# A change to a kernel

A Trainium2 kernel in Tile for eight cores. Each change is traced through the code before it is run; then its result is given, and at the end why.

## The inputs

From the reference program:

~~~python
kernel_name = 'mk_sandwich_d1_jaxref_r8_ac9704'
~~~

The reference program's inputs, by name, type and shape, before any split over the cores:

~~~text
L0_attn_x: bfloat16 [16, 512, 128]
L0_attn_Wq: bfloat16 [128, 512]
L0_attn_Wk: bfloat16 [128, 512]
L0_attn_Wv: bfloat16 [128, 512]
L0_attn_Wo: bfloat16 [512, 128]
L0_ffn_w1_w: bfloat16 [512, 128]
L0_ffn_w1_s: bfloat16 [512]
L0_ffn_w2_w: bfloat16 [512, 128]
L0_ffn_w2_s: bfloat16 [512]
L0_ffn_h1_w: bfloat16 [512, 512]
L0_ffn_h1_s: bfloat16 [512]
L0_ffn_h2_w: bfloat16 [512, 512]
L0_ffn_h2_s: bfloat16 [512]
L0_ffn_w3_w: bfloat16 [128, 512]
L0_ffn_w3_s: bfloat16 [128]
~~~

## The kernel

This version passes the check below.

~~~python
import numpy as np
import ml_dtypes
import concourse.bass as bass
import concourse.tile as tile
from concourse import mybir
BF = mybir.dt.bfloat16
F = mybir.dt.float32
AF = mybir.ActivationFunctionType
OP = mybir.AluOpType
GAMMA = 0.99
EPS = 1e-5
ACT_P = (
    (("As", 0), ("Ms", 0), ("A2", 0), ("Ms", 1)),
)
NB = 2
T = 512
def input_shard_spec():
    return {"L0_attn_x": (("core_a", "core_b", "hbm"), None, None)}
def _tables():
    p = np.arange(128)
    j = np.arange(4)
    eps2 = EPS * GAMMA ** (-2.0 * (2 * p[:, None] + 256 * (j // 2)[None, :] + (j % 2)[None, :]))
    ginv = GAMMA ** (-1.0 * (p[:, None] + 128 * j[None, :]))
    gt = np.broadcast_to(GAMMA ** np.arange(T)[None, :], (128, T))
    return np.ascontiguousarray(np.concatenate([eps2, ginv, gt], axis=1).astype(np.float32))
def kernel(tc, ins, outs):
    nc = tc.nc
    out = outs[0]
    x = ins["L0_attn_x"]
    tab_d = nc.inline_tensor(_tables(), name="ktab")
    from contextlib import ExitStack
    with ExitStack() as es:
        cp = es.enter_context(tc.sbuf_pool(name="const", bufs=1))
        wp = es.enter_context(tc.sbuf_pool(name="work", bufs=2))
        pp = es.enter_context(tc.psum_pool(name="pp", bufs=2))
        def sc_pair():
            return pp.tile([128, 1024], F, name="sc")
        def gn_bank(dt=F):
            return pp.tile([128, 512 if dt == F else 1024], dt, name="gn" if dt == F else "gnb", tag="gn", bufs=4)
        xn = cp.tile([128, NB, 2, 2, 128], BF, name="xn")
        tab = cp.tile([128, 8 + T], F, name="tab")
        wqkv = cp.tile([128, 3, 512], BF, name="wqkv")
        Wo = cp.tile([128, 4, 128], BF, name="Wo")
        xv = x.rearrange("b (h p j) d -> p b h j d", h=2, j=2)
        nc.sync.dma_start(out=xn[:, 0], in_=xv[:, 0])
        nc.scalar.dma_start(out=wqkv[:, 0], in_=ins["L0_attn_Wq"][:, :])
        nc.sync.dma_start(out=wqkv[:, 1], in_=ins["L0_attn_Wk"][:, :])
        nc.sync.dma_start(out=wqkv[:, 2], in_=ins["L0_attn_Wv"][:, :])
        nc.sync.dma_start(out=tab[:], in_=tab_d[:])
        nc.sync.dma_start(out=xn[:, 1], in_=xv[:, 1])
        raw = {}
        for n, ko, ki in (("w1", 4, 1), ("w2", 4, 1), ("h1", 4, 4), ("h2", 4, 4), ("w3", 1, 4)):
            w = cp.tile([128, ko, ki * 128], BF, name="raw_" + n)
            nc.sync.dma_start(out=w[:], in_=ins[f"L0_ffn_{n}_w"].rearrange("(k p) i -> p k i", p=128))
            sv = cp.tile([128, ko], BF, name="s_" + n)
            nc.sync.dma_start(out=sv[:], in_=ins[f"L0_ffn_{n}_s"].rearrange("(k p) -> p k", p=128))
            raw[n] = (w, sv, ko, ki)
        nc.sync.dma_start(out=Wo[:], in_=ins["L0_attn_Wo"].rearrange("(g p) d -> p g d", p=128))
        eps2 = tab[:, 0:4]
        ginv = tab[:, 4:8]
        gt = tab[:, 8:8 + T]
        eps1 = cp.tile([128, 4], F, name="eps1")
        nc.vector.memset(eps1[:], EPS)
        mhalf = cp.tile([128, 4], F, name="mhalf")
        nc.vector.memset(mhalf[:], -0.5)
        warm = cp.tile([128, 4], F, name="warm")
        nc.gpsimd.tensor_tensor(warm[:], eps1[:], mhalf[:], op=OP.pow)
        zero = cp.tile([128, 512], BF, name="zero")
        nc.vector.memset(zero[:], 0.0)
        ident = cp.tile([128, 128], BF, name="ident")
        m_le = cp.tile([128, 128], BF, name="m_le")
        m_lt = cp.tile([128, 128], BF, name="m_lt")
        m_bd = cp.tile([128, 128], BF, name="m_bd")
        for m in (ident, m_le, m_lt, m_bd):
            nc.vector.memset(m[:], 1.0)
        tri = dict(pattern=[[1, 128]], fill=0.0, base=0, channel_multiplier=-1)
        bd3 = m_bd[:].rearrange("p (b r) -> p b r", r=32)
        def build_ident():
            nc.gpsimd.affine_select(ident[:], ident[:], compare_op=OP.is_equal, **tri)
            nc.gpsimd.affine_select(m_le[:], m_le[:], compare_op=OP.is_ge, **tri)
        def build_masks():
            nc.gpsimd.affine_select(m_lt[:], m_lt[:], compare_op=OP.is_gt, **tri)
            nc.gpsimd.affine_select(bd3, bd3, pattern=[[-32, 4], [0, 32]], compare_op=OP.is_ge, fill=0.0, base=0, channel_multiplier=1)
            nc.gpsimd.affine_select(bd3, bd3, pattern=[[32, 4], [0, 32]], compare_op=OP.is_ge, fill=0.0, base=31, channel_multiplier=-1)
        wT = {}
        def prep_scale(n, k0, k1):
            w, sv, ko, ki = raw[n]
            for k in range(k0, k1):
                if n == "w2":
                    nc.vector.tensor_scalar(w[:, k], w[:, k], sv[:, k:k + 1], 0.5, op0=OP.mult, op1=OP.mult)
                else:
                    nc.vector.tensor_scalar(w[:, k], w[:, k], sv[:, k:k + 1], None, op0=OP.mult)
        def prep_tr(n, i0, per, eng):
            w, sv, ko, ki = raw[n]
            if n not in wT:
                wT[n] = cp.tile([128, ki, ko * 128], BF, name="T_" + n)
            ps = gn_bank(BF)
            for i in range(i0, i0 + per):
                for k in range(ko):
                    c = ((i - i0) * ko + k) * 128
                    nc.tensor.transpose(ps[:, c:c + 128], w[:, k, i * 128:(i + 1) * 128], ident[:])
            dst = wT[n][:, i0:i0 + per].rearrange("p a b -> p (a b)")
            if eng:
                nc.vector.tensor_copy(dst, ps[:, 0:512])
            else:
                nc.scalar.copy(dst, ps[:, 0:512])
        def all_prep():
            prep_scale("w1", 0, 4)
            prep_scale("w2", 0, 4)
            yield
            prep_tr("w1", 0, 1, 1)
            prep_scale("w3", 0, 1)
            yield
            prep_tr("w2", 0, 1, 0)
            prep_scale("h1", 0, 2)
            yield
            prep_tr("w3", 0, 4, 1)
            prep_scale("h1", 2, 4)
            yield
            for i in range(4):
                prep_tr("h1", i, 1, i % 2)
                prep_scale("h2", i, i + 1)
                yield
            for i in range(4):
                prep_tr("h2", i, 1, i % 2)
                yield
        def rstd_of(mv, eps_ap, name):
            r = wp.tile([128, 2], F, name=name)
            nc.gpsimd.tensor_tensor(r[:], mv[:, :, 1], eps_ap, op=OP.add)
            nc.gpsimd.tensor_tensor(r[:], r[:], mhalf[:, 0:2], op=OP.pow)
            return r
        def stats(src2, name):
            st = wp.tile([128, 2, 6], F, name=name + "_st")
            mv = wp.tile([128, 2, 2], F, name=name + "_mv")
            for j in range(2):
                nc.vector.bn_stats(st[:, j], src2[:, j])
            for j in range(2):
                nc.vector.bn_aggr(mv[:, j], st[:, j])
            return mv
        def normed(dst, src2, mv, r):
            for j in range(2):
                nc.vector.tensor_scalar(dst[:, j], src2[:, j], mv[:, j, 0:1], r[:, j:j + 1], op0=OP.subtract, op1=OP.mult)
        def norm_steps(src2, name, dst_view, gap):
            mv = stats(src2, name)
            r = rstd_of(mv, eps1[:, 0:2], name + "_r")
            for _ in range(gap):
                yield
            xh = wp.tile([128, 2, 128], BF, name=name + "_xh")
            normed(xh, src2, mv, r)
            if gap > 1:
                yield
            ps = gn_bank(BF)
            for j in range(2):
                nc.tensor.transpose(ps[:, j * 128:(j + 1) * 128], xh[:, j], ident[:])
            if gap:
                yield
            nc.vector.tensor_copy(dst_view, ps[:, 0:256].rearrange("d (j p) -> d j p", j=2))
        class Unit:
            def __init__(self, idx, b, h, gp, xT, oT, prev):
                self.b, self.h, self.gp, self.oT, self.prev = b, h, gp, oT, prev
                self.xT = xT[:, 256 * h:256 * h + 256]
                self.acts = ACT_P[idx % len(ACT_P)]
                self.gc = [slice((2 * gp + gl) * 128, (2 * gp + gl + 1) * 128) for gl in range(2)]
            def pT(self):
                out = []
                for w in range(2):
                    ps = gn_bank()
                    for gl in range(2):
                        nc.tensor.matmul(ps[:, gl * 256:(gl + 1) * 256], wqkv[:, w, self.gc[gl]], self.xT, start=True, stop=True, skip_group_check=True)
                    t = wp.tile([128, 512], BF, name="qk"[w] + "T", bufs=4)
                    nc.scalar.copy(t[:], ps[:])
                    out.append(t)
                self.qT, self.kT = out
            def pN(self):
                gb = ginv[:, 2 * self.h:2 * self.h + 2].unsqueeze(2).broadcast_to([128, 2, 256])
                cols = slice(self.gp * 256, self.gp * 256 + 256)
                out = []
                for w in (1, 2, 0):
                    ps = gn_bank()
                    for i in range(2):
                        nc.tensor.matmul(ps[:, i * 256:(i + 1) * 256], self.xT[:, i * 128:(i + 1) * 128], wqkv[:, w, cols], start=True, stop=True, skip_group_check=True)
                    t = wp.tile([128, 2, 256], BF, name="qkv"[w] + "n", bufs=5)
                    pv = ps[:].rearrange("p (i d) -> p i d", i=2)
                    if w == 2:
                        nc.vector.tensor_tensor(t[:], pv, gb, op=OP.mult)
                    else:
                        nc.scalar.copy(t[:], pv)
                    if w == 1:
                        self.kw = wp.tile([128, 2, 256], BF, name="kw", bufs=5)
                        nc.gpsimd.tensor_tensor(self.kw[:], t[:], gb, op=OP.mult)
                    out.append(t)
                self.kn, self.vn, self.qn = out
            def state_mm(self, ps, src, names, i, first):
                for z, (lh, rh) in enumerate(names):
                    L, R = getattr(src, lh), getattr(src, rh)
                    for gl in range(2):
                        c = slice(gl * 128, (gl + 1) * 128)
                        o = (2 * z + gl) * 128
                        nc.tensor.matmul(ps[:, o:o + 128], L[:, i, c], R[:, i, c],
                                         start=(first and z == 0 and gl == 0), stop=True, skip_group_check=True)
            def state_evac(self, dst, ps, nz):
                nc.vector.tensor_tensor(dst, ps[:, 0:nz * 256].rearrange("p (z d) -> p z d", d=128),
                                        m_bd[:].unsqueeze(1).broadcast_to([128, 2 * nz, 128]), op=OP.mult)
            def state_a(self, names, tag):
                nz = len(names)
                ps = gn_bank()
                t = wp.tile([128, 2, 2 * nz, 128], BF, name=tag)
                if self.h == 1:
                    for i in range(2):
                        self.state_mm(ps, self.prev, names, i, i == 0)
                    self.state_evac(t[:, 0], ps, nz)
                return ps, t, names
            def state_b(self, part):
                ps, t, names = part
                self.state_mm(ps, self, names, 0, self.h == 0)
                self.state_evac(t[:, 1], ps, len(names))
                return t
            def scores(self, lT, rT, strict, nm, bufs):
                t = wp.tile([128, 4, 4, 128], BF, name=nm, bufs=bufs)
                for hp in range(2):
                    ps = sc_pair()
                    for s in range(4):
                        for h in (2 * hp, 2 * hp + 1):
                            c = (h % 2) * 512 + s * 128
                            nc.tensor.matmul(ps[:, c:c + 128],
                                             lT[32 * h:32 * h + 32, s * 128:(s + 1) * 128],
                                             rT[32 * h:32 * h + 32, s * 128:(s + 1) * 128],
                                             start=True, stop=True, skip_group_check=True)
                    bv = ps[:].rearrange("p (s t) -> p s t", t=128)
                    tv = t[:, 2 * hp:2 * hp + 2].rearrange("p h s t -> p (h s) t")
                    if (nm, hp) in self.acts:
                        nc.scalar.copy(tv, bv)
                        nc.gpsimd.affine_select(tv, tv, pattern=[[0, 8], [1, 128]],
                                                compare_op=OP.is_gt if strict else OP.is_ge,
                                                fill=0.0, base=0, channel_multiplier=-1)
                    else:
                        nc.vector.tensor_tensor(tv, bv, (m_lt if strict else m_le)[:].unsqueeze(1).broadcast_to([128, 8, 128]), op=OP.mult)
                return t
            def intra(self, bank, lh, mat):
                for s in range(4):
                    gl, il = s // 2, s % 2
                    for h in range(4):
                        c0 = gl * 128 + h * 32
                        nc.tensor.matmul(bank[32 * h:32 * h + 32, s * 128:(s + 1) * 128], lh[:, il, c0:c0 + 32], mat[:, h, s],
                                         start=False, stop=True, skip_group_check=True)
            def inter_slots(self):
                return [(gl, il, slice((2 * gl + il) * 128, (2 * gl + il + 1) * 128)) for il in ((1,) if self.h == 0 else (0, 1)) for gl in range(2)]
            def inter(self, bank, S, R, first):
                for n, (gl, il, c) in enumerate(self.inter_slots()):
                    nc.tensor.matmul(bank[:, c], S[:, il, gl], R[:, c], start=(first and n == 0), stop=True, skip_group_check=True)
            def sA(self):
                self.As = self.scores(self.kT, self.qT, False, "As", 3)
            def sM(self):
                self.Ms = self.scores(self.qT, self.kT, True, "Ms", 2)
            def sA2(self):
                self.A2 = self.scores(self.qT, self.wT, False, "A2", 2)
            def cs_a(self):
                self.pCS = self.state_a((("kn", "kw"), ("qn", "vn")), "CS")
            def cs_b(self):
                t = self.state_b(self.pCS)
                self.Ss, self.Cs = t[:, :, 0:2], t[:, :, 2:4]
            def g_a(self):
                self.pG = self.state_a((("kn", "Yn"),), "Gs")
            def g_b(self):
                self.Gs = self.state_b(self.pG)
            def w_inter(self):
                self.wb = gn_bank()
                self.inter(self.wb, self.Ss, self.qT, True)
            def w_intra(self):
                self.intra(self.wb, self.kw, self.As)
                self.wT = wp.tile([128, 512], BF, name="wT")
                nc.vector.tensor_tensor(self.wT[:].rearrange("p (g t) -> p g t", g=2), self.wb[:].rearrange("p (g t) -> p g t", g=2),
                                        gt[:, self.h * 256:self.h * 256 + 256].unsqueeze(1).broadcast_to([128, 2, 256]), op=OP.mult)
            def sY(self):
                yb = gn_bank()
                for n, (gl, il, c) in enumerate(self.inter_slots()):
                    nc.tensor.matmul(yb[:, (il * 2 + gl) * 128:(il * 2 + gl + 1) * 128], self.kT[:, c], self.Cs[:, il, gl],
                                     start=(n == 0), stop=True, skip_group_check=True)
                for s in range(4):
                    gl, il = s // 2, s % 2
                    for h in range(4):
                        c0 = gl * 128 + h * 32
                        nc.tensor.matmul(yb[:, il * 256 + c0:il * 256 + c0 + 32], self.Ms[:, h, s], self.vn[:, il, c0:c0 + 32],
                                         start=False, stop=True, skip_group_check=True)
                self.Yn = wp.tile([128, 2, 256], BF, name="Yn", bufs=5)
                nc.scalar.mul(self.Yn[:].rearrange("p i d -> p (i d)"), yb[:], -1.0)
            def o_inter(self):
                self.ob = gn_bank()
                self.inter(self.ob, self.Cs, self.wT, True)
                self.inter(self.ob, self.Gs, self.qT, False)
            def o_intra(self):
                self.intra(self.ob, self.Yn, self.As)
                self.intra(self.ob, self.vn, self.A2)
                nc.scalar.copy(self.oT[:, 2 * self.gp:2 * self.gp + 2].rearrange("p g t -> p (g t)"), self.ob[:])
        def post_steps(b, h, oT, send, gap):
            if gap > 1:
                yield
            ps = gn_bank()
            for j in range(2):
                for g in range(4):
                    nc.tensor.matmul(ps[:, j * 128:(j + 1) * 128],
                                     oT[:, g].rearrange("p (t j) -> p j t", j=2)[:, j], Wo[:, g],
                                     start=(g == 0), stop=(g == 3))
            y2 = wp.tile([128, 2, 128], F, name="y2")
            nc.scalar.copy(y2[:].rearrange("p j d -> p (j d)"), ps[:, 0:256])
            yield
            mv = stats(y2, "ln2")
            r = rstd_of(mv, eps2[:, 2 * h:2 * h + 2], "ln2_r")
            for _ in range(gap):
                yield
            yl = wp.tile([128, 2, 128], BF, name="yl")
            normed(yl, y2, mv, r)
            x2 = wp.tile([128, 2, 128], F, name="x2", bufs=3)
            nc.vector.tensor_tensor(x2[:], yl[:], xn[:, b, h], op=OP.add)
            x2T = wp.tile([128, 256], BF, name="x2T")
            yield
            yield from norm_steps(x2, "ln3", x2T[:].rearrange("d (j p) -> d j p", j=2), gap)
            yield
            h0 = wp.tile([128, 4, 256], BF, name="h0")
            flat = lambda ap: ap.rearrange("p a t -> p (a t)")
            for k2 in range(2):
                p1, p2 = gn_bank(), gn_bank()
                for nm, p in (("w1", p1), ("w2", p2)):
                    for kk in range(2):
                        k = 2 * k2 + kk
                        nc.tensor.matmul(p[:, kk * 256:(kk + 1) * 256], wT[nm][:, 0, k * 128:(k + 1) * 128], x2T[:], start=True, stop=True, skip_group_check=True)
                g = wp.tile([128, 512], BF, name="gate")
                nc.scalar.activation(g[:], p1[:], AF.Tanh, scale=0.5)
                sg = wp.tile([128, 512], BF, name="silu")
                nc.vector.scalar_tensor_tensor(sg[:], g[:], 1.0, p1[:], op0=OP.add, op1=OP.mult)
                nc.vector.tensor_tensor(flat(h0[:, 2 * k2:2 * k2 + 2]), p2[:], sg[:], op=OP.mult)
                yield
            cur = h0
            for n in ("h1", "h2"):
                nx = wp.tile([128, 4, 256], BF, name="act_" + n)
                for k2 in range(2):
                    p = gn_bank()
                    for kk in range(2):
                        k = 2 * k2 + kk
                        for i in range(4):
                            nc.tensor.matmul(p[:, kk * 256:(kk + 1) * 256], wT[n][:, i, k * 128:(k + 1) * 128], cur[:, i], start=(i == 0), stop=(i == 3), skip_group_check=True)
                    nc.scalar.activation(flat(nx[:, 2 * k2:2 * k2 + 2]), p[:], AF.Gelu)
                    yield
                cur = nx
            if gap > 1:
                yield
            ps = gn_bank()
            for j in range(2):
                for i in range(4):
                    nc.tensor.matmul(ps[:, j * 128:(j + 1) * 128], cur[:, i, j * 128:(j + 1) * 128], wT["w3"][:, i],
                                     start=(i == 0), stop=(i == 3))
            y2 = wp.tile([128, 2, 128], F, name="y2")
            nc.scalar.copy(y2[:].rearrange("p j d -> p (j d)"), ps[:, 0:256])
            yield
            mv = stats(y2, "ln4")
            r = rstd_of(mv, eps1[:, 0:2], "ln4_r")
            for _ in range(gap):
                yield
            yl = wp.tile([128, 2, 128], BF, name="yl4")
            normed(yl, y2, mv, r)
            final = cp.tile([128, 2, 128], BF, name=f"final{b}{h}")
            nc.vector.tensor_tensor(final[:], yl[:], x2[:], op=OP.add)
            for _ in range(gap):
                yield
            send(2 * b + h, final)
        every = [cp.tile([128, 8, 256], BF, name=f"every{k}") for k in range(4)]
        ov = out.rearrange("(r b) (h p j) d -> p b h r (j d)", b=NB, h=2, j=2)
        def send(k, final):
            cc.remote_dma_broadcast_einops(every[k][:], final[:].rearrange("p j d -> p (j d)"), remote_sem=cc.sems[k], repeat="R p f -> S p R f")
        def store(k):
            cc.wait_inc(cc.sems[k], 16, acquire=[every[k][:]])
            for r in range(0, 8, 4):
                nc.sync.dma_start(out=ov[:, k // 2, k % 2, r:r + 4], in_=every[k][:, r:r + 4])
        xTs = [wp.tile([128, T], BF, name="xT") for _ in range(NB)]
        oTs = [wp.tile([128, 4, 256], BF, name="oT", bufs=4) for _ in range(4)]
        U = []
        for idx in range(8):
            b, h, gp = idx // 4, (idx // 2) % 2, idx % 2
            U.append(Unit(idx, b, h, gp, xTs[b], oTs[2 * b + h], U[idx - 2] if h else None))
        def ln1(b, h, gap):
            return norm_steps(xn[:, b, h], "ln1", xTs[b][:, 256 * h:256 * h + 256].rearrange("d (p j) -> d j p", j=2), gap)
        lanes = []
        def warm_pe(n):
            wm = gn_bank()
            for _ in range(n):
                nc.tensor.matmul(wm[:], zero[:, 0:128], zero[:], start=True, stop=True)
        def point(k=1):
            for _ in range(k):
                for ln in list(lanes):
                    if next(ln, "end") == "end":
                        lanes.remove(ln)
        def ln1_rest():
            for b, h in ((0, 1), (1, 0), (1, 1)):
                yield from ln1(b, h, 2)
                yield
        ET = mybir.EngineType
        with tc.collective(replica_groups=[list(range(8))], shared_outs=[e[:] for e in every], sems=4) as cc:
            with tc.manual_schedule(engines={ET.PE, ET.Activation, ET.DVE, ET.Pool}):
                build_ident()
                warm_pe(10)
                for _ in ln1(0, 0, 0):
                    pass
                build_masks()
                lanes.append(ln1_rest())
                U[0].pT()
                U[0].pN()
                point()
                U[1].pT()
                U[0].sA()
                point()
                U[1].pN()
                point()
                U[0].sM()
                point()
                U[0].cs_a()
                U[0].cs_b()
                for n in range(8):
                    if n == 0:
                        lanes.append(all_prep())
                    has1, has2 = n + 1 < 8, n + 2 < 8
                    if has1:
                        U[n + 1].sA()
                    U[n].w_inter()
                    if n > 0:
                        U[n - 1].o_inter()
                    U[n].w_intra()
                    point()
                    if n > 0:
                        U[n - 1].o_intra()
                    if n in (2, 4, 6):
                        lanes.append(post_steps((n - 2) // 4, (n // 2 - 1) % 2, oTs[n // 2 - 1], send, 2))
                    if has1:
                        U[n + 1].cs_a()
                    if has2:
                        U[n + 2].pT()
                    point()
                    if has1:
                        U[n + 1].sM()
                    U[n].sY()
                    if has1:
                        U[n + 1].cs_b()
                    point()
                    U[n].g_a()
                    point()
                    U[n].sA2()
                    point()
                    U[n].g_b()
                    if has2:
                        U[n + 2].pN()
                    point()
                U[7].o_inter()
                U[7].o_intra()
                warm_pe(6)
                lanes.append(post_steps(1, 1, oTs[3], send, 1))
                while lanes:
                    point()
                for k in range(4):
                    store(k)
~~~

## The check

Each version is built for the chip and then run in the instruction-level simulator with its race detector on. The run must end, and the outputs must be finite and agree with the reference within bounds. A version can fail by a data race, a semaphore race, a deadlock, NaN or inf, wrong values, a read of memory that it has not written, or a refusal by the build. The simulator fills memory that was never written with NaN and refuses most reads of bytes that still belong to an earlier tile. Tile gives a tile its slot at its first write; tiles of one tag take their slots in the order in which the code first writes them, while other ready work may be reordered; a deadlock over slots is found when the kernel is built.

## Change 1, to the kernel above

~~~diff
--- before.py
+++ after.py
@@ -395,6 +395,7 @@
                 yield
         ET = mybir.EngineType
         with tc.collective(replica_groups=[list(range(8))], shared_outs=[e[:] for e in every], sems=4) as cc:
+            rate = [(1, 1, 1, 1, 1, 1)] * 2 + [(0, 1, 0, 1, 0, 1)] * 6
             with tc.manual_schedule(engines={ET.PE, ET.Activation, ET.DVE, ET.Pool}):
                 build_ident()
                 warm_pe(10)
@@ -424,7 +425,7 @@
                     if n > 0:
                         U[n - 1].o_inter()
                     U[n].w_intra()
-                    point()
+                    point(rate[n][0])
                     if n > 0:
                         U[n - 1].o_intra()
                     if n in (2, 4, 6):
@@ -433,25 +434,24 @@
                         U[n + 1].cs_a()
                     if has2:
                         U[n + 2].pT()
-                    point()
+                    point(rate[n][1])
                     if has1:
                         U[n + 1].sM()
                     U[n].sY()
                     if has1:
                         U[n + 1].cs_b()
-                    point()
+                    point(rate[n][2])
                     U[n].g_a()
-                    point()
+                    point(rate[n][3])
                     U[n].sA2()
-                    point()
+                    point(rate[n][4])
                     U[n].g_b()
                     if has2:
                         U[n + 2].pN()
-                    point()
+                    point(rate[n][5])
                 U[7].o_inter()
                 U[7].o_intra()
-                warm_pe(6)
-                lanes.append(post_steps(1, 1, oTs[3], send, 1))
+                lanes.insert(0, post_steps(1, 1, oTs[3], send, 1))
                 while lanes:
                     point()
                 for k in range(4):
~~~

### Trace

1. The diff, hunk by hunk.
 - Hunk 1 adds a Python list `rate`: rows 0 and 1 are six ones, rows 2 to 7 are `(0, 1, 0, 1, 0, 1)`. It has eight rows for `n` in 0..7, with no buffer.
 - Hunk 2 turns the first `point()` of the loop into `point(rate[n][0])`.
 - Hunk 3 does so for the other five points. For n ≥ 2 the lanes advance three times per trip instead of six. Touched: every work tag and `gn` bank used by `post_steps`.
 - The same hunk removes `warm_pe(6)` (one `gn` bank, read by nothing), and replaces `lanes.append(...)` of the last `post_steps` by `lanes.insert(0, ...)`, so that lane moves first in each round.

2. Do the early lanes still finish in time? `ln1_rest` takes five calls per block. Four points precede the loop, and n=0 and n=1 give twelve more, so its copies fall on calls 5, 10 and 15, all before n=2. `U[4].pT()` at n=2 and `U[6].pT()` at n=4 therefore read written `xT` columns. `all_prep` has twelve yields: 1 scale, 3 for w1/w2/w3, 4 h1, 4 h2. The twelve points of n=0 and n=1 run them all, so every `wT` is written before any `post_steps` reads it. Closed by the two rows of ones.

3. Calls of `post_steps` with gap=2, counted from the yields:
 - 1 nothing; 2 Wo matmuls and `y2`; 3 ln2 stats; 4 nothing; 5 `yl` and `x2`;
 - 6 ln3 stats; 7 nothing; 8 `xh`; 9 transposes into a bank; 10 copy to `x2T`;
 - 11–12 `h0`; 13–14 `act_h1`; 15–16 `act_h2`; 17 nothing; 18 w3 and `y2`;
 - 19 ln4 stats; 20 nothing; 21 `yl4` and `final`; 22 nothing; 23 `send`.
 With gap=1 (last lane, D): 1 `y2`; 2 stats; 3 `yl`, `x2`; 4 ln3 stats; 5 `xh` and transposes; 6 copy; 7–8 `h0`; 9–10 h1; 11–12 h2; 13 w3; 14 stats; 15 `final`; 16 `send`.

4. Positions after the change. Lane A is appended at n=2 before point index 1: calls 1–3 in n=2, 4–6 in n=3, 7–9 in n=4, 10–12 in n=5, 13–15 in n=6, 16–18 in n=7. Lane B is appended at n=4 and stands at 12 after n=7. Lane C is appended at n=6 and stands at 6. At the tail the list is [D, A, B, C]. Before the change A made 5+6+6+6=23 calls by the end of n=5, B ended by n=7, and only C and D met at the tail. Four `post_steps` lanes now overlap.

5. PSUM, `gn` with four slots. With gap=2, the only `post_steps` bank held across a point is that of call 9 to 10. For A that spans from the last point of n=4 to index 1 of n=5. In between come `wb`, `ob`, the CS bank of `U[6]` and two `pT` banks. Peak use is three (`ps`, `wb`, `ob`); `w_intra` and `o_intra` release two, and then CS and the `pT` banks come. Would a rotating choice of slot make `pT` wait for A's copy? That copy is on DVE behind the `wT` multiply and the CS evacuation, neither of which needs `pT`, so it still arrives. For B, n=7 has no `cs_a` or `pT`. In the tail, D holds its call-5 bank while C11 takes `p1` and `p2`: three. No cycle here.

6. `y2`, two slots. C's `y2` is written at call 2 (n=6) and last read at C5 (n=7, index 3). A18 writes its second `y2` at n=7, index 5, and reads it last at A21. D1 writes another, so A's and D's are live: two. B18 falls in tail round 6, after both. This fits.

7. `x2`, declared `name="x2", bufs=3`. The writes are `nc.vector.tensor_tensor(x2[:], yl[:], xn[:, b, h], op=OP.add)` at A5 (n=3), B5 (n=5), C5 (n=7) and D3. The last reader is `nc.vector.tensor_tensor(final[:], yl[:], x2[:], op=OP.add)`, at call 21 for A, B and C. Tail round t runs D_t, A_(18+t), B_(12+t), C_(6+t) in that order.
 - Round 1: D1, A19, B13, C7.
 - Round 2: D2, A20, B14, C8.
 - Round 3: D3, A21, B15, C9.
 Is any `x2` free at D3? A's is read at A21, later in the same round; B's at B21, round 9; C's at C21, round 15. All three slots are held.

8. Can A21 be taken ahead of D3? Both the `x2` write and the `final` read are `nc.vector` instructions, and DVE is in the engine set of `tc.manual_schedule(engines={ET.PE, ET.Activation, ET.DVE, ET.Pool})`, which by its name and set keeps the code's order on that engine. The Trainium skill's page on the TensorEngine says VectorE's queue is strict FIFO, so once ordered, the later read cannot overtake the waiting write. D3's write waits for A's slot, and A's slot waits for a read queued behind D3's write: a cycle on one engine. With `append`, D would stand last: D3 would follow A21 in round 3 and find a free slot. So `insert(0)` together with the halved rate closes the cycle. A scheduler free to move A21 earlier would escape it, but the manual order argues against that.

9. The remaining tags.
 - `x2T`: C10 in round 4 to C12 in round 6, D6 in round 6: two of two.
 - `h0`: B11 (n=7) to B14 (round 2), C11 (round 5) to C14 (round 8), D7 in round 7 to D10: two.
 - `act_h1`: C13 (round 7) to C16 (round 10), D9 in round 9: two.
 - `act_h2`: C15 (round 9) to C18 (round 12), D11 in round 11: two.
 - `oT` has four slots for four tiles; `final` has a name for each block.

10. Sends. A sends in round 5, B in 11, D in 16, C in 17 by code order, each with its own `cc.sems[k]` and `every[k]`. `store(k)` waits on its own semaphore, so the swap of k=2 and k=3 gives no shared count. The removed `warm_pe(6)` wrote a bank that nothing read, and no wait goes with it.

11. Weighing. The early lanes, PSUM banks, other tags and semaphores hold. The `x2` tag does not: a fourth tile is first written while three are live, and the read that would free one comes later on the same in-order engine. It does not depend on timing, only on code order. The forecast is a slot deadlock, found when the kernel is built.

Verdict before the run: it deadlocks (chance of passing: 5 in 100).

### Result

The version deadlocked.

~~~text
concourse.bass_interp.DeadlockException: Deadlock detected!
Tile x2_2183 (needed by I-2184, InstTensorTensor from kernel.py::314) is waiting for a slot of tag 'x2' (without tag= or offset=, a tile's tag is its name) of pool 'work' (bufs=3); all of that tag's slots are held by x2_1166, x2_1605, x2_2026.
If the tiles on a line above must be live at the same time, raise bufs= for their tag or give some of them another tag.
Core 0, ins I-2187, InstTensorScalarPtr from kernel.py::142 deadlocked waiting for instruction I-2184, InstTensorTensor from kernel.py::314 to start in instruction I-2187
Core 0, ins I-2188, InstTensorScalarPtr from kernel.py::142 deadlocked waiting for instruction I-2187, InstTensorScalarPtr from kernel.py::142 to start in instruction I-2188
Core 0, ins I-2190, InstTensorTensor from kernel.py::362 deadlocked waiting for instruction I-2187, InstTensorScalarPtr from kernel.py::142 to complete in instruction I-2190
Core 0, ins I-2190, InstTensorTensor from kernel.py::362 deadlocked waiting for instruction I-2188, InstTensorScalarPtr from kernel.py::142 to complete in instruction I-2190
Core 0, ins I-2207, InstBNStats from kernel.py::136 deadlocked waiting for instruction I-2184, InstTensorTensor from kernel.py::314 to complete in instruction I-2207
Core 0, ins I-2207, InstBNStats from kernel.py::136 deadlocked waiting for instruction I-2190, InstTensorTensor from kernel.py::362 to start in instruction I-2207
Core 0, ins I-2208, InstBNStats from kernel.py::136 deadlocked waiting for instruction I-2184, InstTensorTensor from kernel.py::314 to complete in instruction I-2208
Core 0, ins I-2208, InstBNStats from kernel.py::136 deadlocked waiting for instruction I-2207, InstBNStats from kernel.py::136 to start in instruction I-2208
Core 0, ins I-2209, InstBNStatsAggregate from kernel.py::138 deadlocked waiting for instruction I-2207, InstBNStats from kernel.py::136 to complete in instruction I-2209
Core 0, ins I-2209, InstBNStatsAggregate from kernels/til
~~~

## Trying a fix

Step 7 found this fault: x2_2183 is D3's tile, and x2_1166, x2_1605 and x2_2026 are the tiles of A, B and C that hold all three slots. A repair needs a fourth slot for tag 'x2'; it keeps `lanes.insert(0, ...)` and `rate` as they are.

~~~diff
--- before.py
+++ after.py
@@ -311,5 +311,5 @@
             yl = wp.tile([128, 2, 128], BF, name="yl")
             normed(yl, y2, mv, r)
-            x2 = wp.tile([128, 2, 128], F, name="x2", bufs=3)
+            x2 = wp.tile([128, 2, 128], F, name="x2", bufs=4)
             nc.vector.tensor_tensor(x2[:], yl[:], xn[:, b, h], op=OP.add)
             x2T = wp.tile([128, 256], BF, name="x2T")
~~~

Only four `post_steps` lanes exist, each with one `x2`, so four slots never make a write wait. The cost is 1 KiB per partition, on a total near 165 KiB against about 208 KiB usable. The two-slot tags peak at two live tiles, and the `gn` banks at three of four. The remaining risk is a second fault later in the tail, hidden by the early stop, such as the changed send order; it looks small. Chance of passing: 94 in 100.

The patched version passed the check.

The run confirms that four slots for `x2` are enough, and that the changed send order passes; it was not run on a chip. The patch cures the fault for the check: it adds no order and gives up no part of the change, only 1 KiB per partition. The 165 KiB is too high: the printed tiles add up to about 157 KiB per partition with the fourth slot. `lanes.append` for the last lane is another place to mend, but no run tested it with `rate`. No run tested the removal of `warm_pe(6)` alone.

## Why change 1 failed

The rule: when the code order of an engine is kept, a tile's first write must not wait for a slot whose freeing read stands later in that order, or depends on work that does. Here D3's write stood before A21, the first read that would free one of the three slots held by A, B and C. This follows from the message (all slots held) and from the order that `manual_schedule` keeps on DVE. Before the change, A ended at n=5 and B at n=7, so D's `x2` met only C's, and three slots were enough.

On a chip. The build stops while the instructions are being ordered, so no program exists and nothing reaches a chip.

The trace in hindsight. The forecast was right, and steps 7 and 8 decided it; both hold. Step 8 read the kept order from the name and engine set of `manual_schedule`, and left open that a scheduler might move A21 earlier. The deadlock settles that: the waits "to start" in the message follow the code order on DVE. Steps 5, 6, 9 and 10 found no second fault in the banks, the other tags or the sends, and the patched version passed.

To carry over. When a change slows generator lanes and puts a new one at the front under a manual schedule, count the live tiles of each shared tag at the new lane's first write, and check that the read which frees a slot does not stand behind that write: it must come earlier in the code on the same engine, or run on another engine without depending on anything behind the write.
